# A change to a kernel

A Trainium2 kernel in raw Bass. Each change is traced through the code before it is run; then its result is given, and at the end why.

## The inputs

From the reference program:

~~~python
kernel_name = 'mk_cond_seq_d4_seqx_r8_0c1cfa'
~~~

The reference program's inputs, by name, type and shape:

~~~text
x: float32 [2, 512, 128]
cond_1024: float32 [2, 128]
fside_1x1xSxS_0: float32 [1, 1, 512, 512]
L0_cond_norm_g: float32 [128]
L0_cond_norm_b: float32 [128]
L0_cond_Wq: float32 [128, 128]
L0_cond_bq: float32 [128]
L0_cond_Wk: float32 [128, 128]
L0_cond_bk: float32 [128]
L0_cond_Wv: float32 [128, 128]
L0_cond_bv: float32 [128]
L0_cond_emb_W: float32 [128, 256]
L0_cond_emb_b: float32 [256]
L0_cond_sn_g: float32 [128]
L0_cond_sn_b: float32 [128]
L0_cond_out_W: float32 [128, 128]
L0_cond_out_b: float32 [128]
L1_cond_ada_w: float32 [128, 768]
L1_cond_ada_b: float32 [768]
L1_cond_ssm_w1: float32 [128, 128]
L1_cond_ssm_b1: float32 [128]
L1_cond_ssm_w2: float32 [128, 128]
L1_cond_ssm_b2: float32 [128]
L1_cond_ff_w1: float32 [128, 256]
L1_cond_ff_b1: float32 [256]
L1_cond_ff_w2: float32 [256, 128]
L1_cond_ff_b2: float32 [128]
L2_cond_norm1_g: float32 [128]
L2_cond_norm1_b: float32 [128]
L2_cond_Wq: float32 [128, 128]
L2_cond_Wk: float32 [128, 128]
L2_cond_Wv: float32 [128, 128]
L2_cond_Wo: float32 [128, 128]
L2_cond_norm2_g: float32 [128]
L2_cond_norm2_b: float32 [128]
L2_cond_W1: float32 [128, 512]
L2_cond_W2: float32 [512, 128]
L2_cond_ada_W: float32 [128, 768]
L2_cond_ada_b: float32 [768]
L3_cond_qkv_w: float32 [384, 128]
L3_cond_q_bias: float32 [128]
L3_cond_v_bias: float32 [128]
L3_cond_scale_mul: float32 [1, 16, 1, 1]
L3_cond_proj_w: float32 [128, 128]
L3_cond_proj_b: float32 [128]
L3_cond_fc1_w: float32 [512, 128]
L3_cond_fc1_b: float32 [512]
L3_cond_fc2_w: float32 [128, 512]
L3_cond_fc2_b: float32 [128]
L3_cond_ada_w: float32 [768, 128]
L3_cond_ada_b: float32 [768]
~~~

## The kernel

This version passes the check below. Parts that the changes do not touch are left out, as marked.

~~~python
from contextlib import ExitStack
import numpy as np
import concourse.bass as bass
from concourse import mybir
ALU = mybir.AluOpType
ACT = mybir.ActivationFunctionType
AX = mybir.AxisListType
F32 = mybir.dt.float32
F32R = mybir.dt.float32r
P = 128
B, T, H, DH = 2, 512, 16, 8
TT = T // P
HG = 4
NG = B * H // HG
NE = NG * HG * TT
GB = H // HG
SP = 32
ROLES = 4
SHIFT_ROLE = 3
RING = 3
LN_SCALE, ROOT_LN_SCALE = 2.0 ** 16, 2.0 ** 8
NPROB = 16
BOUND, BIAS_RANGE = 60.0, 80.0
BANKS = 3
LAG = 26
LN_EPS = [1e-5, 1e-5, 1e-6, 1e-6, 1e-5, 1e-5, 1e-6, 1e-6]
NLN = len(LN_EPS)
LN_STATE = [0, None, 1, 2, 3, 4, 5, 6]
SHIFTED = (0, 4, 6)
NMOD = 20
NUP = 7
NO_BIAS = (3, 4)
W_LOADS = [
    [("ones", 128), ("center", 128), ("cond", 2), ("scales", 16), ("vec", 100), ("mod0", 256), ("ident", 128), ("blocks", 128), ("l0_q", 128),
     ("l0_k", 128), ("l0_v", 128), ("l0_bq", 128), ("l0_bv", 128), ("l0_o", 128)],
    [("mod", 18 * 128), ("l1_a", 128), ("l1_b", 128), ("l1_c", 256), ("l1_d", 256)],
    [("cos", 512), ("sin", 512), ("qcos", 512), ("qsin", 512), ("l2_q", 128), ("l2_qr", 128), ("l2_k", 128),
     ("l2_kr", 128), ("l2_v", 128), ("l2_o", 512), ("sumsel", HG), ("sumwide", 128), ("l2_a", 512), ("l2_b", 512)],
    [("l3_q", 128), ("l3_k", 128), ("l3_v", 128), ("l3_bv", 128), ("l3_o", 512), ("l3_a", 512), ("l3_b", 512)],
]
NHID = 11
VEC = {}
_at = 0
for _name, _n in [("modb", NMOD), ("g", 2 * NLN), ("b", 2 * NLN), ("outb", 2 * NUP), ("eps", NLN), ("bk", 1),
                  ("hidden", NHID), ("l3_bq", 1), ("scale", 1)]:
    VEC[_name] = _at
    _at += _n
NVEC = 100
MLPS = [
    (2, 1, "l1_a", "l1_b", 0, ACT.Gelu, 1),
    (3, 2, "l1_c", "l1_d", 1, ACT.Gelu_apprx_tanh, 2),
    (5, 4, "l2_a", "l2_b", 3, ACT.Gelu, 4),
    (7, 4, "l3_a", "l3_b", 7, ACT.Gelu_apprx_tanh, 6),
]
MLPS_BLOCKS = {m[2]: m[1] for m in MLPS}
def build(nc, xT, loads, bias_q, bias_k, rows_q, rows_k, out):
    ctx = ExitStack()
    with ctx:
        def sb(name, shape, dt=F32):
            return ctx.enter_context(nc.sbuf_tensor(name, shape, dt))
        def sem(name):
            return ctx.enter_context(nc.semaphore(name))
        wt, load_of = {}, {}
        tiles = []
        for n, cols in enumerate(W_LOADS):
            tile = sb(f"weights{n}", [P, sum(c for _, c in cols)])
            tiles.append(tile)
            at = 0
            for name, c in cols:
                wt[name] = tile[:, at:at + c]
                load_of[name] = n
                at += c
        vec = wt["vec"]
        ones, center_w, ident, blocks, sumsel = wt["ones"], wt["center"], wt["ident"], wt["blocks"], wt["sumsel"]
        state = [sb(f"state{k}", [P, B, T]) for k in range(2)]
        state_b = sb("state_b", [P, B, T])
# ... lines 77 to 83 left out
        silc = sb("silc", [P, 2])
        mods = sb("mods", [P, NMOD, B])
        scale1 = sb("scale1", [P, NLN - 1, B])
        ln_a = sb("ln_a", [P, NLN, B])
        ln_t = sb("ln_t", [P, NLN - 1, B])
        ln_b = sb("ln_b", [P, NLN, B])
        hid_b = sb("hid_b", [P, NHID, B])
        gate = sb("gate", [P, NUP, B])
        gate_b = sb("gate_b", [P, NUP, B])
        qs = sb("qs", [P, B, T])
        qd = hid[:, 0]
        qe = hid[:, 1]
        qp = hid[:, 2]
        qmx = sb("qmx", [P, B, TT * H])
        qsum = sb("qsum", [P, B, TT * H])
        kmx = sb("kmx", [P, B, 4])
        ke = hid[:, 3]
        ktok = lnv
        vtok = sq
        qT = rstd
        ysb = qs
        silh = xc
        qh = [hid[:, t].bitcast(F32R) for t in range(2)]
        ql = [hid[:, 2 + t].bitcast(F32R) for t in range(2)]
        vx = sb("vx", [P, NG, TT, HG, SP])
        qg = [sb(f"qg{u}", [P, T], F32R) for u in range(RING)]
        kg = [sb(f"kg{u}", [P, HG, T], F32R) for u in range(RING)]
        diag = sb("diag", [P, T])
        mx = [sb(f"mx{u}", [P, TT * HG]) for u in range(2)]
        nmx = [sb(f"nmx{u}", [P, TT, 2, HG], F32R) for u in range(2)]
        mrow = [sb(f"mrow{u}", [HG * 2, T], F32R) for u in range(2)]
        prob = [sb(f"prob{n}", [P, 2, T]) for n in range(NPROB // 2)]
        osb = [sb(f"osb{u}", [P, T]) for u in range(2)]
        inv = [sb(f"inv{u}", [P, TT * HG]) for u in range(2)]
        onorm = hid[:, :, :, :].rearrange("p a b t -> p (a b) t")
        junk = [sb(f"junk{n}", [P, T]) for n in range(2)]
        ctxm = junk[0][:, 0:B * P].rearrange("p (b n) -> p b n", b=B)
        bq_sb = wt["mod"][:, 0:TT * T].rearrange("p (q n) -> p q n", q=TT)
        bk_all = sb("bias_k", [P, TT, T])
        bk_sb = [bk_all[:, t, :] for t in range(TT)]
        qmul = sb("qmul", [P, 3])
        flag = sb("flag", [1, 1], mybir.dt.int32)
        smax = sb("smax", [1, 3])
        bmax = sb("bmax", [P, TT])
        bmin = sb("bmin", [P, TT])
        brange = sb("brange", [P, TT])
        over = sb("over", [P, 1])
        over_all = sb("over_all", [P, 1])
        scratch = {(a, t): nc.dram_tensor(f"split_{t}{a}", [NG * HG * DH, ROLES, T], F32).ap()
                   for a in range(2) for t in "qk"}
        ps = ctx.enter_context(nc.psum_tensor("ps", [P, 8, T], F32))
        ld_x = [sem(f"ld_x{b}") for b in range(B)]
        ld_w = [sem(f"ld_w{n}") for n in range(len(W_LOADS))]
        ld_bq, ld_bk = sem("ld_bias_q"), sem("ld_bias_k")
        s_silc, s_modmm, s_mod, s_modok = sem("silu_cond"), sem("mod_products"), sem("mod_steps"), sem("mods_ready")
        s_x, s_xb = sem("x_ready"), sem("x_plus_bias")
        s_xc, s_sq, s_var, s_lnv, s_rstd, s_xnn, s_ln = (
            sem(n) for n in ("ln_centered", "ln_square", "ln_var", "ln_log", "ln_rstd", "ln_scaled", "ln_out"))
        s_hbmm, s_hb = sem("hidden_bias_products"), sem("hidden_bias")
        s_m1, s_hid, s_m2 = sem("mlp_first"), sem("mlp_hidden"), sem("mlp_second")
        s_q0, s_k0, s_v0 = sem("l0_q"), sem("l0_k"), sem("l0_v")
        s_qstep, s_qd, s_qe, s_qp = sem("l0_q_steps"), sem("l0_q_shifted"), sem("l0_q_exp"), sem("l0_q_probs")
        s_kstep, s_kb, s_ke = sem("l0_k_steps"), sem("l0_k_shift"), sem("l0_k_exp")
        s_vtok, s_ktT, s_ktok, s_ctx, s_ctxm, s_qTp, s_qT, s_y, s_ysb, s_silh, s_o0 = (
            sem(n) for n in ("l0_v_ready", "l0_k_turned", "l0_k_tokens", "l0_ctx", "l0_ctx_ready", "l0_q_turned",
                             "l0_q_features", "l0_y", "l0_y_ready", "l0_silu", "l0_out"))
        s_rows = sem("rows_written")
        s_ones, s_qmul = sem("ones_rows"), sem("scale_clipped")
        att = []
        for a in range(3):
            att.append({n: sem(f"{n}{a}") for n in (
                "stage0", "stage1", "stage2", "b_raw", "b_exp", "pv", "o_copied", "o_spread",
                "o_norm") + (("bias_exp", "dv_biased", "gp_biased", "o_sum", "o_inv") if a == 2 else
                             ("mrow_in0", "mrow_in1", "a_score", "a_max", "nm_hi", "nm_lo", "m_turned", "m_row", "o_log", "o_rec"))})
            if a == 1:
                att[a]["b_score"] = sem("b_score1")
            if a < 2:
                att[a] |= {n: sem(f"{n}{a}") for n in (
                    "qkv", "rot", "qsum", "hi", "lo", "split_w0", "split_w1", "split_w2", "v_mm", "v_ready", "proj", "t1", "t2", "qf",
                    "nrm", "q_scale", "ln")}
        BOUNDED = 2
        s_flag0, s_over, s_flag, s_bmax, s_bshift, s_bdiag, s_bspread, s_bks = (
            sem(n) for n in ("flag_steps", "over_bounds_summed", "flag", "bias_max", "bias_shifted", "bias_diag",
                             "bias_shift_spread", "bias_k_shifted"))
        s_out = sem("out_written")
        def w(name, a=0, n=P):
            return wt[name][:, a:a + n]
        def prob_of(e):
            return prob[e % NPROB // 2][:, e % 2, :]
        def out_bank(v, i):
            return 6 + i % 2 if v == BOUNDED else 6
        def turn_bank(v, i):
            return 6 + i % 2 if v == BOUNDED else 7
        def v1(name, k=0):
            return vec[:, VEC[name] + k:VEC[name] + k + 1]
        def x_ready(eng, k, b):
            if k == 0:
                eng.wait_ge(ld_x[b], 16)
            else:
                eng.wait_ge(s_x, 2 * (k - 1) + b + 1)
        def loaded(eng, name):
            eng.wait_ge(ld_w[load_of[name]], 16)
        def nth(n, b):
            return 2 * n + b + 1
        def by_bound(eng, program):
            eng.wait_ge(s_flag, 1)
            unbounded = eng.value_load(flag[0:1, 0:1], min_val=0, max_val=1)
            with eng.If(unbounded == 0):
                program(BOUNDED)
            with eng.Else():
                program(1)
# ... lines 195 to 201 left out
        def _(sp):
# ... lines 203 to 213 left out
            for a in range(2):
                s = att[a]
                def send(piece):
                    b, rows = ((0, slice(0, SP)), (0, slice(SP, P)), (1, slice(0, P)))[piece]
                    count = rows.stop - rows.start
                    done = att[a][f"split_w{piece}"]
                    for t in range(2):
                        dst = scratch[a, "qk"[t]][b * P + rows.start:b * P + rows.stop]
                        sp.wait_ge(att[a]["hi"], 2 * b + t + 1)
                        sp.dma_start((dst[:, 0:2, :], dst[:, 0:3:2, :])[t],
                                     qh[t][rows, b, :].bitcast(F32).unsqueeze(1).to_broadcast([count, 2, T])).then_inc(done, 16)
                        sp.wait_ge(att[a]["lo"], 2 * b + t + 1)
                        sp.dma_start(dst[:, 2 - t, :], ql[t][rows, b, :].bitcast(F32)).then_inc(done, 16)
                def groups(v):
                    s = att[v]
                    def stage(i):
                        if i >= RING:
                            sp.wait_ge(s["b_raw"], 16 * (i - RING + 1))
                        if i in (0, 1, GB):
                            sp.wait_ge(att[a][f"split_w{(0, 1, GB).index(i)}"], 16 * 4)
                        done = s[f"stage{i % RING}"]
                        sp.dma_start(qg[i % RING][:].bitcast(F32),
                                     scratch[a, "q"][i * SP:(i + 1) * SP].rearrange("d r n -> (d r) n")).then_inc(done, 16)
                        for j in range(HG):
                            rows = slice(SP * j, SP * (j + 1))
                            sp.dma_start(kg[i % RING][rows, j, :].bitcast(F32), scratch[a, "k"][(i * HG + j) * DH:(i * HG + j + 1) * DH].rearrange("d r n -> (d r) n")
                                         ).then_inc(done, 16)
                    def stage_m(i):
                        sp.wait_ge(s["m_row"], i + 1)
                        for t in range(2):
                            sp.dma_start(qg[i % RING][SHIFT_ROLE + ROLES * t::SP, :].bitcast(F32),
                                         mrow[i % 2][t * HG:(t + 1) * HG, :].bitcast(F32)).then_inc(s[f"mrow_in{i % 2}"], 16)
                    stage(0)
                    send(1)
                    stage(1)
                    send(2)
                    if v != BOUNDED:
                        stage_m(0)
                    for i in range(NG):
                        if i + 2 < NG:
                            stage(i + 2)
                        if v != BOUNDED and i + 1 < NG:
                            stage_m(i + 1)
                send(0)
                sp.wait_ge(s_rows, 64)
                if a == 0:
                    sp.wait_ge(s_ones, RING)
                    groups(0)
                else:
                    by_bound(sp, groups)
            for b in range(B):
                x_ready(sp, NUP, b)
                sp.dma_start(out[:, b, :], state[NUP % 2][:, b, :]).then_inc(s_out, 16)
            sp.wait_ge(s_out, 16 * B)
        @block.tensor
        def _(pe):
            mm = nc.tensor.matmul
            def center(n, b):
                if LN_STATE[n] is None:
                    pe.wait_ge(s_ysb, b + 1)
                    src = ysb
                else:
                    x_ready(pe, LN_STATE[n], b)
                    src = state[LN_STATE[n] % 2]
                mm(ps[:, b, :], center_w, src[:, b, :], start=True, stop=True).then_inc(s_xc, 1)
            def variance(n, b):
                pe.wait_ge(s_sq, nth(n, b))
                mm(ps[:, 2 + b, :], ones, sq[:, b, :], start=True, stop=True).then_inc(s_var, 1)
            def norm(n):
                for b in range(B):
                    center(n, b)
                for b in range(B):
                    variance(n, b)
            def mlp_first(m, b, j):
                n, nb, w1 = MLPS[m][0:3]
                c = b * nb + j
                if j == 0:
                    pe.wait_ge(s_ln, nth(n, b))
                if c >= 4:
                    pe.wait_ge(s_hid, mlp_base[m] + c - 3)
                mm(ps[:, 4 + c % 4, :], w(w1, j * P), xm[:, b, :], start=True, stop=True).then_inc(s_m1, 1)
            def mlp_second(m):
                _, nb, _, w2, _, _, _ = MLPS[m]
                def term(b, j):
                    pe.wait_ge(s_hid, mlp_base[m] + b * nb + j + 1)
                    return mm(ps[:, b, :], w(w2, j * P), hid[:, j, b, :], start=(j == 0), stop=(j == nb - 1))
                return term
            def branch_and_norm(terms, term, done, n, following=None):
                for j in range(terms):
                    last = term(0, j)
                last.then_inc(done, 1)
                for j in range(terms):
                    if j == 1 and n is not None:
                        center(n, 0)
                    if j == 2 and n is not None:
                        variance(n, 0)
                    last = term(1, j)
                last.then_inc(done, 1)
                if n is None:
                    return
                if terms == 1:
                    center(n, 0)
                if terms == 2:
                    variance(n, 0)
                center(n, 1)
                if terms == 1:
                    variance(n, 0)
                if following is not None:
                    mlp_first(following, 0, 0)
                variance(n, 1)
            def mlp(m, n, begun=0, following=None):
                nb = MLPS[m][1]
                for c in range(begun, 2 * nb):
                    mlp_first(m, c // nb, c % nb)
                branch_and_norm(nb, mlp_second(m), s_m2, n, following)
            def attention(a):
                s = att[a]
                def softmax(v):
                    s = att[v]
                    ring = 2 * BANKS if v == BOUNDED else BANKS
                    def a_block(n):
                        i, qt, j = n // 16, n % 16 // 4, n % 4
                        if n % 16 == 0:
                            pe.wait_ge(s[f"stage{i % RING}"], (1 + HG) * 16 * (i // RING + 1))
                        if n >= BANKS:
                            pe.wait_ge(s["a_max"], n - BANKS + 1)
                        mm(ps[:, BANKS + n % BANKS, :], qg[i % RING][:, qt * P:(qt + 1) * P], kg[i % RING][:, j, :],
                           start=True, stop=True).then_inc(s["a_score"], 1)
                    def turn_max(i):
                        pe.wait_ge(s["nm_lo"], i + 1)
                        if i >= 1:
                            pe.wait_ge(s["m_row"], i)
                        if i >= 3:
                            pe.wait_ge(s["o_log"], i - 2)
                        for qt in range(TT):
                            last = nc.tensor.transpose(ps[0:2 * HG, 7, qt * P:(qt + 1) * P],
                                                       nmx[i % 2][:, qt, :, :].rearrange("p t j -> p (t j)").bitcast(F32),
                                                       ident)
                        last.then_inc(s["m_turned"], 1)
                    def score(e):
                        i, kt, j = e // 16, e % 16 // 4, e % 4
                        if e % 16 == 0:
                            if v == BOUNDED:
                                pe.wait_ge(s[f"stage{i % RING}"], (1 + HG) * 16 * (i // RING + 1))
                            else:
                                pe.wait_ge(s[f"mrow_in{i % 2}"], 32 * (i // 2 + 1))
                        if e >= ring:
                            pe.wait_ge(s["b_exp"], e - ring + 1)
                        mm(ps[:, e % ring, :], kg[i % RING][:, j, kt * P:(kt + 1) * P], qg[i % RING][:],
                           start=True, stop=True).then_inc(s["b_raw"], 1)
                    def values(n):
                        i, kt = n // TT, n % TT
# ... lines 366 to 376 left out
                        for j in range(HG):
                            last = mm(ps[SP * j:SP * (j + 1), out_bank(v, i), :], vx[:, i, kt, j, :], prob_of(4 * n + j),
                                      start=(kt == 0), stop=(kt == TT - 1))
                        last.then_inc(s["pv"], 1)
                    def turn_sums(i):
                        pe.wait_ge(s["o_copied"], i + 1)
                        for qt in range(TT):
                            last = mm(ps[:, turn_bank(v, i), qt * HG:(qt + 1) * HG], osb[i % 2][:, qt * P:(qt + 1) * P], sumsel,
                                      start=True, stop=True)
                        last.then_inc(s["o_sum"], 1)
                    def spread_sums(i):
                        pe.wait_ge(s["o_copied"], i + 1)
                        if i >= 1:
                            pe.wait_ge(s["o_log"], i)
                        pe.wait_ge(s["m_row"], min(i + 3, NG))
                        mm(ps[:, 7, :], wt["sumwide"], osb[i % 2][:], start=True, stop=True).then_inc(s["o_spread"], 1)
                    def spread(i):
                        pe.wait_ge(s["o_inv"], i + 1)
                        for qt in range(TT):
                            for j in range(HG):
                                wide = inv[i % 2][:, qt * HG + j:qt * HG + j + 1].to_broadcast([P, SP])
                                last = mm(ps[SP * j:SP * (j + 1), turn_bank(v, i), qt * P:(qt + 1) * P], wide, ident, start=True, stop=True)
                        last.then_inc(s["o_spread"], 1)
                    pe.wait_ge(att[a]["rot"], (8, 2)[a])
                    pe.wait_ge(att[a]["qf"], 4)
                    pe.wait_ge(att[a]["v_ready"], B * TT)
                    if v != BOUNDED:
                        for n in range(LAG):
                            if n == 20:
                                turn_max(0)
                            a_block(n)
                    back = 13 if v == BOUNDED else ring + 3
                    for e in range(NE + back - 2):
                        i = e // 16
                        if e < NE:
                            score(e)
                        if v != BOUNDED and e + LAG < NE:
                            a_block(e + LAG)
                        if e >= back and (e - back) % 4 == 0:
                            values((e - back) // 4)
                        if v != BOUNDED and e % 16 == 9 and i + 1 < NG:
                            turn_max(i + 1)
                        if v == 0 and e == NE - 8:
                            pe.wait_ge(s_bdiag, TT)
                            mm(ps[:, BANKS, :], ones, diag[:], start=True, stop=True).then_inc(s_bspread, 1)
                            pe.wait_ge(s_flag0, 3)
                            mm(ps[:, BANKS + 1, 0:1], ones, over_all[:], start=True, stop=True).then_inc(s_over, 1)
                        if v != BOUNDED and e % 16 == 13 and 1 <= i < NG:
                            spread_sums(i - 1)
                        if v == BOUNDED and e % 16 == 3 and 2 <= i:
                            turn_sums(i - 2)
                        if v == BOUNDED and e % 16 == 7 and 2 <= i:
                            spread(i - 2)
                    if v == BOUNDED:
                        turn_sums(NG - 1)
                        spread(NG - 1)
                    else:
                        spread_sums(NG - 1)
                    def project(b, g):
                        pe.wait_ge(s["o_norm"], b * GB + g + 1)
                        return mm(ps[:, b, :], w(("l2_o", "l3_o")[a], g * P), onorm[:, b * GB + g, :],
                                  start=(g == 0), stop=(g == GB - 1))
                    branch_and_norm(GB, project, att[a]["proj"], (5, 7)[a], following=(2, 3)[a])
                if a == 0:
                    for b in range(B):
                        pe.wait_ge(s_ln, nth(4, b))
                        if b == 0:
                            loaded(pe, "l2_q")
                        for n, name in enumerate(("l2_q", "l2_qr", "l2_k", "l2_kr")):
                            if b:
                                pe.wait_ge(s["rot"], n + 1)
                            mm(ps[:, 4 + n, :], w(name), xm[:, b, :], start=True, stop=True).then_inc(s["qkv"], 1)
                        for t in range(TT):
                            last = mm(ps[:, b, t * P:(t + 1) * P], xm[:, b, t * P:(t + 1) * P], w("l2_v"),
                                      start=True, stop=True)
                        last.then_inc(s["v_mm"], 1)
                else:
                    for b in range(B):
                        pe.wait_ge(s_ln, nth(6, b))
                        for n, name in enumerate(("l3_q", "l3_k")):
                            mm(ps[:, 4 + 2 * b + n, :], w(name), xm[:, b, :], start=True, stop=True).then_inc(s["qkv"], 1)
                        for t in range(TT):
                            last = mm(ps[:, b, t * P:(t + 1) * P], xm[:, b, t * P:(t + 1) * P], w("l3_v"),
                                      start=True, stop=True)
                        last.then_inc(s["v_mm"], 1)
                        for n in range(2 * b, 2 * b + 2):
                            pe.wait_ge(s["t1"], n + 1)
                            if n >= 2:
                                pe.wait_ge(s["t2"], n - 1)
                            mm(ps[:, 2 + n % 2, :], blocks, (xc, sq)[n % 2][:, n // 2, :],
                               start=True, stop=True).then_inc(s["qsum"], 1)
                if a == 0:
                    softmax(0)
                else:
                    by_bound(pe, softmax)
            loaded(pe, "ones")
            pe.wait_ge(s_silc, 1)
            norm(0)
            for b in range(B):
                pe.wait_ge(s_ln, nth(0, b))
                for t in range(TT):
                    last = mm(ps[:, 4 + b, t * P:(t + 1) * P], xm[:, b, t * P:(t + 1) * P], w("l0_q"), start=True, stop=True)
                last.then_inc(s_q0, 1)
                for t in range(TT):
                    last = mm(ps[:, b, t * P:(t + 1) * P], xm[:, b, t * P:(t + 1) * P], w("l0_v"), start=True, stop=True)
                last.then_inc(s_v0, 1)
                mm(ps[:, 2 + b, :], w("l0_k"), xm[:, b, :], start=True, stop=True).then_inc(s_k0, 1)
            for j in range(NMOD):
                if j == 2:
                    loaded(pe, "mod")
                wj = w("mod0", j * P) if j < 2 else w("mod", (j - 2) * P)
                last = mm(ps[:, 7, 2 * j:2 * j + 2], wj, silc[:], start=True, stop=True)
            last.then_inc(s_modmm, 1)
            pe.wait_ge(s_mod, 1)
            for b in range(B):
                pe.wait_ge(s_ke, b + 1)
                for t in range(TT):
                    last = nc.tensor.transpose(ps[:, 6 + b, t * P:(t + 1) * P], ke[:, b, t * P:(t + 1) * P], ident)
                last.then_inc(s_ktT, 1)
            for b in range(B):
                pe.wait_ge(s_ktok, b + 1)
                pe.wait_ge(s_vtok, b + 1)
                for t in range(TT):
                    last = mm(ps[:, b, 0:P], ktok[:, b, t * P:(t + 1) * P], vtok[:, b, t * P:(t + 1) * P],
                              start=(t == 0), stop=(t == TT - 1))
                last.then_inc(s_ctx, 1)
            for b in range(B):
                pe.wait_ge(s_qp, b + 1)
                for t in range(TT):
                    last = nc.tensor.transpose(ps[:, 4 + b, t * P:(t + 1) * P], qp[:, b, t * P:(t + 1) * P], ident)
                last.then_inc(s_qTp, 1)
            for b in range(B):
                pe.wait_ge(s_qT, b + 1)
                pe.wait_ge(s_ctxm, b + 1)
                mm(ps[:, 2 + b, :], ctxm[:, b, :], qT[:, b, :], start=True, stop=True).then_inc(s_y, 1)
            norm(1)
            pe.wait_ge(s_modok, 6)
            for n, _, w1, _, first, _, _ in MLPS:
                loaded(pe, w1)
                for j in range(MLPS_BLOCKS[w1]):
                    c = first + j
                    last = mm(ps[:, 7, 2 * c:2 * c + 2], w(w1, j * P), ln_b[:, n, :], start=True, stop=True)
            last.then_inc(s_hbmm, 1)
            def l0_out(b, _):
                pe.wait_ge(s_silh, b + 1)
                return mm(ps[:, b, :], w("l0_o"), silh[:, b, :], start=True, stop=True)
            branch_and_norm(1, l0_out, s_o0, 2)
            mlp(0, 3)
            mlp(1, 4)
            attention(0)
            mlp(2, 6, begun=1)
            loaded(pe, "l3_q")
            attention(1)
            mlp(3, None, begun=1)
        @block.vector
        def _(dv):
            V = nc.vector
            def norm(n, b):
                dv.wait_ge(s_rstd, nth(n, b))
                dv.wait_ge(s_xc, nth(n, b))
                if n in SHIFTED:
                    V.scalar_tensor_tensor(out=xn[:, b, :], in0=ps[:, b, :], scalar=ln_a[:, n, b:b + 1],
                                           in1=rstd[:, b, :], op0=ALU.mult, op1=ALU.mult).then_inc(s_xnn, 1)
                    dv.wait_ge(s_xnn, nth(SHIFTED.index(n), b))
                    V.tensor_scalar(xm[:, b, :], xn[:, b, :], ln_b[:, n, b:b + 1], None, ALU.add).then_inc(s_ln, 1)
                else:
                    V.scalar_tensor_tensor(out=xm[:, b, :], in0=ps[:, b, :], scalar=ln_a[:, n, b:b + 1],
                                           in1=rstd[:, b, :], op0=ALU.mult, op1=ALU.mult).then_inc(s_ln, 1)
            def update(k, b, ready, base):
                dv.wait_ge(ready, base + b + 1)
                if k in NO_BIAS:
                    x_ready(dv, k, b)
                    src = state[k % 2]
                else:
                    dv.wait_ge(s_xb, [0, 1, 2, None, None, 3, 4][k] * 2 + b + 1)
                    src = state_b
                V.scalar_tensor_tensor(out=state[(k + 1) % 2][:, b, :], in0=ps[:, b, :], scalar=gate[:, k, b:b + 1],
                                       in1=src[:, b, :], op0=ALU.mult, op1=ALU.add).then_inc(s_x, 1)
            def update_and_norm(k, ready, base, n):
                for b in range(B):
                    update(k, b, ready, base)
                for b in range(B):
                    if n is not None:
                        norm(n, b)
            def split_pair(s, b, t, src, ready, count):
                dv.wait_ge(ready, count)
                dv.wait_ge(s["hi"], 2 * b + t + 1)
                V.tensor_tensor(ql[t][:, b, :], src, qh[t][:, b, :].bitcast(F32), ALU.subtract).then_inc(s["lo"], 1)
            def attention(a):
                s = att[a]
                if a == 0:
                    for b in range(B):
                        for t in range(2):
                            dst = xn[:, b, :] if t == 0 else junk[b][:]
                            for n in range(2 * t, 2 * t + 2):
                                name, turned = (("qcos", xc), ("qsin", sq), ("cos", lnv), ("sin", rstd))[n]
                                dv.wait_ge(s["qkv"], 4 * b + n + 1)
                                V.tensor_tensor(turned[:, b, :], ps[:, 4 + n, :], wt[name], ALU.mult).then_inc(s["rot"], 1)
                            dv.wait_ge(s["rot"], 4 * b + 2 * t + 2)
# ... lines 576 to 580 left out
                    def values(b):
                        dv.wait_ge(s["v_mm"], b + 1)
                        if b == 0:
                            dv.wait_ge(att[0]["pv"], NE // HG)
                        for t in range(TT):
                            V.tensor_tensor(vx[:, b * GB:(b + 1) * GB, t, :, 0:DH],
                                            ps[:, b, t * P:(t + 1) * P].rearrange("p (g j d) -> p g j d", g=GB, j=HG),
                                            wt["l3_bv"].rearrange("p (g j d) -> p g j d", g=GB, j=HG),
                                            ALU.add).then_inc(s["v_ready"], 1)
# ... lines 590 to 610 left out
                def softmax(v):
                    s = att[v]
                    def maximum(n):
                        i, c = n // 16, n % 16
                        dv.wait_ge(s["a_score"], n + 1)
                        dst = mx[i % 2][:, c:c + 1]
                        bank = ps[:, BANKS + n % BANKS, :]
                        if v == 0:
                            V.tensor_reduce(dst, bank, AX.X, ALU.max).then_inc(s["a_max"], 1)
                        else:
                            if n >= 2:
                                dv.wait_ge(s["a_max"], n - 1)
                            V.tensor_tensor_reduce(junk[n % 2][:], bank, bq_sb[:, c // 4, :], 1.0, -3e38,
                                                   ALU.add, ALU.max, dst).then_inc(s["a_max"], 1)
                        if c == 15:
# ... lines 626 to 634 left out
                    def invert(i):
                        dv.wait_ge(s["o_sum"], i + 1)
                        if i >= 2:
                            dv.wait_ge(s["o_spread"], i - 1)
                        V.reciprocal(inv[i % 2][:], ps[:, turn_bank(v, i), 0:TT * HG]).then_inc(s["o_inv"], 1)
                    def normalise(i):
                        if v == BOUNDED:
                            dv.wait_ge(s["o_spread"], i + 1)
                            by = ps[:, turn_bank(v, i), :]
                        else:
                            dv.wait_ge(s["o_rec"], i + 1)
                            by = rstd[:, i % 2, :]
                        V.tensor_tensor(onorm[:, i, :], osb[i % 2][:], by, ALU.mult).then_inc(s["o_norm"], 1)
                    def add_bias(e):
                        bank = ps[:, e % BANKS, :]
                        dv.wait_ge(s["b_raw"], e + 1)
                        V.tensor_tensor(bank, bank, bk_sb[e % 16 // 4], ALU.add).then_inc(s["b_score"], 1)
                    if v != BOUNDED:
                        for n in range(NE):
# ... lines 654 to 690 left out
                    softmax(0)
                else:
                    by_bound(dv, softmax)
            def bias_maxima():
                dv.wait_ge(ld_bq, 16)
                V.tensor_reduce(bmax[:], bq_sb, AX.X, ALU.max).then_inc(s_bmax, 1)
                dv.wait_ge(s_bmax, 1)
                for t in range(TT):
                    V.tensor_scalar(diag[:, t * P:(t + 1) * P], ident, bmax[:, t:t + 1], float(P),
                                    ALU.mult, ALU.mult).then_inc(s_bdiag, 1)
            def bias_range():
                V.tensor_reduce(bmin[:], bq_sb, AX.X, ALU.min).then_inc(s_bmax, 1)
                dv.wait_ge(s_bmax, 2)
                V.tensor_tensor(brange[:], bmax[:], bmin[:], ALU.subtract).then_inc(s_bmax, 1)
                dv.wait_ge(s_bmax, 3)
                V.tensor_reduce(over[:], brange[:], AX.X, ALU.max).then_inc(s_bmax, 1)
                dv.wait_ge(s_bmax, 4)
                V.tensor_scalar(over_all[:], over[:], BIAS_RANGE, None, ALU.is_gt).then_inc(s_flag0, 1)
            def bias_shift():
                for t in range(TT):
                    V.tensor_scalar(bq_sb[:, t, :], bq_sb[:, t, :], bmax[:, t:t + 1], None,
                                    ALU.subtract).then_inc(s_bshift, 1)
                dv.wait_ge(s_bspread, 1)
                dv.wait_ge(ld_bk, 16)
                for t in range(TT):
                    V.tensor_tensor(bk_sb[t], bk_sb[t], ps[:, BANKS, :], ALU.subtract).then_inc(s_bks, 1)
                dv.wait_ge(s_over, 1)
                V.tensor_tensor(smax[:, 2:3], ps[0:1, BANKS + 1, 0:1], smax[:, 1:2], ALU.add).then_inc(s_flag0, 1)
                dv.wait_ge(s_flag0, 4)
                V.tensor_scalar(flag[:], smax[:, 2:3], 0.0, None, ALU.is_gt).then_inc(s_flag, 1)
            dv.wait_ge(ld_w[0], 16)
            V.tensor_reduce(smax[:, 0:1], wt["scales"][0:1, :], AX.X, ALU.max).then_inc(s_flag0, 1)
            dv.wait_ge(s_flag0, 1)
            V.tensor_scalar(smax[:, 1:2], smax[:, 0:1], float(np.log(BOUND)), None, ALU.is_gt).then_inc(s_flag0, 1)
            dv.wait_ge(ld_w[0], 16)
            V.tensor_copy(ln_a[:, 0, :], vec[:, VEC["g"]:VEC["g"] + 2]).then_inc(s_modok, 1)
            V.tensor_copy(ln_b[:, 0, :], vec[:, VEC["b"]:VEC["b"] + 2]).then_inc(s_modok, 1)
            V.tensor_copy(gate[:, 0, :], wt["cond"]).then_inc(s_modok, 1)
            dv.wait_ge(s_modok, 2)
            for b in range(B):
                norm(0, b)
            for b in range(B):
                dv.wait_ge(s_k0, b + 1)
                V.tensor_reduce(kmx[:, b, 0:1], ps[:, 2 + b, :], AX.X, ALU.max).then_inc(s_kstep, 1)
                dv.wait_ge(s_kstep, 2 * b + 1)
                V.tensor_tensor(kmx[:, b, 1:2], kmx[:, b, 0:1], v1("bk"), ALU.add).then_inc(s_kstep, 1)
                dv.wait_ge(s_kstep, 2 * b + 2)
                V.tensor_tensor(kmx[:, b, 2:3], v1("bk"), kmx[:, b, 1:2], ALU.subtract).then_inc(s_kb, 1)
            h8 = "p (h d) -> p h d"
            for b in range(B):
                dv.wait_ge(s_q0, b + 1)
                V.tensor_tensor(qs[:, b, :].rearrange("p (t n) -> p t n", t=TT),
                                ps[:, 4 + b, :].rearrange("p (t n) -> p t n", t=TT),
                                wt["l0_bq"].unsqueeze(1).to_broadcast([P, TT, P]), ALU.add).then_inc(s_qstep, 1)
                dv.wait_ge(s_qstep, 2 * b + 1)
                V.tensor_reduce(qmx[:, b, :], qs[:, b, :].rearrange(h8, d=DH), AX.X, ALU.max).then_inc(s_qstep, 1)
                dv.wait_ge(s_qstep, 2 * b + 2)
                V.tensor_tensor(qd[:, b, :].rearrange(h8, d=DH), qs[:, b, :].rearrange(h8, d=DH),
                                qmx[:, b, :].unsqueeze(2).to_broadcast([P, TT * H, DH]), ALU.subtract).then_inc(s_qd, 1)
            dv.wait_ge(s_modmm, 1)
            V.tensor_tensor(mods[:], ps[:, 7, 0:2 * NMOD].rearrange("p (m b) -> p m b", b=B),
                            vec[:, VEC["modb"]:VEC["modb"] + NMOD].unsqueeze(2).to_broadcast([P, NMOD, B]),
                            ALU.add).then_inc(s_mod, 1)
            dv.wait_ge(s_mod, 1)
            V.tensor_scalar(scale1[:], mods[:, 0:7, :], 1.0, None, ALU.add).then_inc(s_mod, 1)
            V.tensor_copy(gate[:, 1:NUP, :], mods[:, 14:20, :]).then_inc(s_mod, 1)
            dv.wait_ge(s_mod, 3)
            V.tensor_tensor(ln_a[:, 1:NLN, :], scale1[:],
                            vec[:, VEC["g"] + 2:VEC["g"] + 2 * NLN].rearrange("p (n b) -> p n b", b=B),
                            ALU.mult).then_inc(s_modok, 1)
            V.tensor_tensor(ln_t[:], scale1[:], vec[:, VEC["b"] + 2:VEC["b"] + 2 * NLN].rearrange("p (n b) -> p n b", b=B),
                            ALU.mult).then_inc(s_mod, 1)
            dv.wait_ge(s_modok, 3)
            V.tensor_tensor(gate_b[:], gate[:], vec[:, VEC["outb"]:VEC["outb"] + 2 * NUP].rearrange("p (n b) -> p n b", b=B),
                            ALU.mult).then_inc(s_modok, 1)
            dv.wait_ge(s_mod, 4)
            V.tensor_tensor(ln_b[:, 1:NLN, :], ln_t[:], mods[:, 7:14, :], ALU.add).then_inc(s_modok, 1)
            for b in range(B):
                dv.wait_ge(s_v0, b + 1)
                dv.wait_ge(s_var, nth(0, b))
                V.tensor_tensor(vtok[:, b, :].rearrange("p (t n) -> p t n", t=TT),
                                ps[:, b, :].rearrange("p (t n) -> p t n", t=TT),
                                wt["l0_bv"].unsqueeze(1).to_broadcast([P, TT, P]), ALU.add).then_inc(s_vtok, 1)
# ... lines 774 to 781 left out
            for b in range(B):
# ... lines 783 to 785 left out
                dv.wait_ge(s_ctx, b + 1)
                V.scalar_tensor_tensor(out=ctxm[:, b, :], in0=ps[:, b, 0:P], scalar=kmx[:, b, 0:1], in1=blocks,
                                       op0=ALU.mult, op1=ALU.mult).then_inc(s_ctxm, 1)
            for b in range(B):
# ... lines 790 to 795 left out
            V.tensor_tensor(hid_b[:], ps[:, 7, 0:2 * NHID].rearrange("p (c b) -> p c b", b=B),
                            vec[:, VEC["hidden"]:VEC["hidden"] + NHID].unsqueeze(2).to_broadcast([P, NHID, B]),
                            ALU.add).then_inc(s_hb, 1)
            update_and_norm(0, s_o0, 0, 2)
# ... lines 800 to 808 left out
        def _(act):
            A = nc.scalar.activation
            def log_exp_table():
                nc.scalar.preload_act_table_set("natural_log_exp_and_others")
            def norm(n, terms=1):
                log_exp_table()
                def square(b):
                    act.wait_ge(s_xc, nth(n, b))
                    A(sq[:, b, :], ps[:, b, :], ACT.Square).then_inc(s_sq, 1)
                square(0)
                if terms == 1:
                    square(1)
                for b in range(B):
                    if terms > 1 and b == 1:
                        square(1)
                    act.wait_ge(s_var, nth(n, b))
                    A(lnv[:, b, :], ps[:, 2 + b, :], ACT.Ln, bias=v1("eps", n)).then_inc(s_lnv, 1)
                    act.wait_ge(s_lnv, nth(n, b))
                    A(rstd[:, b, :], lnv[:, b, :], ACT.Exp, scale=-0.5).then_inc(s_rstd, 1)
            def mlp(m):
                _, nb, _, _, bias, func, _ = MLPS[m]
                base = mlp_base[m]
                if m == 0:
                    act.wait_ge(s_hb, 1)
                for b in range(B):
                    for j in range(nb):
                        act.wait_ge(s_m1, base + b * nb + j + 1)
                        A(hid[:, j, b, :], ps[:, 4 + (b * nb + j) % 4, :], func,
                          bias=hid_b[:, bias + j, b:b + 1]).then_inc(s_hid, 1)
            def attention(a):
# ... lines 839 to 869 left out
                def softmax(v):
                    s = att[v]
                    ring = 2 * BANKS if v == BOUNDED else BANKS
                    def m_row(i):
                        act.wait_ge(s["m_turned"], i + 1)
                        if i >= 2:
                            act.wait_ge(s[f"mrow_in{i % 2}"], 32 * (i // 2))
                        A(mrow[i % 2][:], ps[0:2 * HG, 7, :], ACT.Copy).then_inc(s["m_row"], 1)
                    def copy_o(i):
                        act.wait_ge(s["pv"], TT * (i + 1))
                        if i >= 2:
                            act.wait_ge(s["o_norm"], i - 1)
                        A(osb[i % 2][:], ps[:, out_bank(v, i), :], ACT.Copy).then_inc(s["o_copied"], 1)
                    def invert(i):
                        act.wait_ge(s["o_spread"], i + 1)
                        A(lnv[:, i % 2, :], ps[:, 7, :], ACT.Ln).then_inc(s["o_log"], 1)
                        act.wait_ge(s["o_log"], i + 1)
                        if i >= 2:
                            act.wait_ge(s["o_norm"], i - 1)
                        A(rstd[:, i % 2, :], lnv[:, i % 2, :], ACT.Exp, scale=-1.0).then_inc(s["o_rec"], 1)
                    if v != BOUNDED:
                        m_row(0)
                    if v == BOUNDED:
                        for t in range(TT):
                            act.wait_ge(s_bks, t + 1)
                            A(bk_sb[t], bk_sb[t], ACT.Exp).then_inc(s["bias_exp"], 1)
                        for n in range(NE // 2):
                            i, c = n // 8, n % 8
                            act.wait_ge(s["b_raw"], 2 * n + 2)
                            if 2 * n >= NPROB:
                                act.wait_ge(s["pv"], (2 * n - NPROB) // 4 + 1)
                            A(prob[n % (NPROB // 2)][:], ps[:, 2 * n % ring:2 * n % ring + 2, :],
                              ACT.Exp).then_inc(s["b_exp"], 2)
                            if c == 5 and i >= 1:
                                copy_o(i - 1)
                    else:
                        for e in range(NE):
                            i = e // 16
                            if v == 1:
                                act.wait_ge(s["b_score"], e + 1)
                            else:
                                act.wait_ge(s["b_raw"], e + 1)
                            if e >= NPROB:
                                act.wait_ge(s["pv"], (e - NPROB) // 4 + 1)
                            A(prob_of(e), ps[:, e % ring, :], ACT.Exp).then_inc(s["b_exp"], 1)
                            if e % 16 == 4 and i >= 1:
                                copy_o(i - 1)
                            if e % 16 == 8 and i + 1 < NG:
                                m_row(i + 1)
                            if e % 16 == 13 and i >= 1:
                                invert(i - 1)
                    copy_o(NG - 1)
                    if v != BOUNDED:
                        invert(NG - 1)
                if a == 0:
                    softmax(0)
                else:
                    by_bound(act, softmax)
            loaded(act, "cond")
            A(silc[:], wt["cond"], ACT.Silu).then_inc(s_silc, 1)
            norm(0)
            for b in range(B):
# ... lines 932 to 961 left out
        def _(gp):
            G = nc.gpsimd
            for u in range(RING):
                G.memset(kg[u][:].bitcast(F32), 0.0).then_inc(s_ones, 1)
            G.memset(vx[:, :, :, :, DH:DH + 1], 1.0).then_inc(s_ones, 1)
            G.memset(vx[:, :, :, :, DH + 1:SP], 0.0).then_inc(s_ones, 1)
            gp.wait_ge(ld_w[0], 16)
            G.tensor_scalar(qmul[:, 0:1], v1("scale"), float(np.log(100.0)), None, ALU.min).then_inc(s_qmul, 1)
            def biased(k):
                for b in range(B):
                    x_ready(gp, k, b)
                    G.tensor_scalar(state_b[:, b, :], state[k % 2][:, b, :], gate_b[:, k, b:b + 1], None,
                                    ALU.add).then_inc(s_xb, 1)
            def attention(a):
                s = att[a]
                def softmax(v):
                    s = att[v]
                    if v == BOUNDED:
                        gp.wait_ge(s["bias_exp"], TT)
                        for n in range(NE // HG):
                            i, kt = n // TT, n % TT
                            gp.wait_ge(s["b_exp"], 4 * n + 4)
                            G.tensor_tensor(prob_of(4 * n + 3), prob_of(4 * n + 3), bk_sb[kt],
                                            ALU.mult).then_inc(s["gp_biased"], 1)
                if a == 1:
                    by_bound(gp, softmax)
            gp.wait_ge(s_modok, 6)
            biased(0)
            biased(1)
            biased(2)
            attention(0)
            biased(5)
            attention(1)
            biased(6)
def kernel(**inputs):
# ... lines 997 to 1000 left out
    def strips(w):
        o = np.zeros((GB, HG, SP, P), f)
        o[:, :, :DH] = w.reshape(GB, HG, DH, P)
        return o.reshape(GB, P, P).transpose(1, 0, 2).reshape(P, GB * P)
    def blocked(w):
        return w.reshape(-1, P, w.shape[1]).transpose(1, 0, 2).reshape(P, -1)
# ... lines 1007 to 1011 left out
    cos, sin = np.tile(cos, (H, 1)), np.tile(sin, (H, 1))
# ... lines 1013 to 1023 left out
    modb = np.stack([Bm[l][j] for l, j in order], 1)
    one, zero = np.ones(P, f), np.zeros(P, f)
    def twice(cols):
        return np.stack([c for c in cols for _ in range(B)], 1)
    vec = np.zeros((P, NVEC), f)
    def put(name, cols):
        cols = cols.reshape(P, -1)
        vec[:, VEC[name]:VEC[name] + cols.shape[1]] = cols
    put("modb", modb)
    put("g", twice([d["L0_cond_norm_g"], d["L0_cond_sn_g"], one, one, d["L2_cond_norm1_g"], d["L2_cond_norm2_g"], one, one]))
# ... lines 1034 to 1036 left out
    put("eps", np.tile(np.array(LN_EPS, f), (P, 1)))
# ... lines 1038 to 1042 left out
    def wide(row):
        return np.tile(row[None], (P, 1))
    blk = np.kron(np.eye(H, dtype=f), np.ones((DH, DH), f))
    sel = np.zeros((P, HG), f)
    for j in range(HG):
        sel[SP * j + DH, j] = 1
    qkv = d["L3_cond_qkv_w"].T
    parts = {
        "ones": np.full((P, P), 1.0 / P, f), "center": np.eye(P, dtype=f) - f(1.0 / P), "cond": d["cond_1024"].T, "scales": wide(d["L3_cond_scale_mul"].reshape(H)), "vec": vec, "mod0": mod[:, 0:2].reshape(P, -1),
        "mod": mod[:, 2:].reshape(P, -1), "ident": np.eye(P, dtype=f), "blocks": blk, "sumsel": sel, "sumwide": np.repeat(sel, SP, 1),
        "l0_q": d["L0_cond_Wq"], "l0_k": d["L0_cond_Wk"], "l0_v": d["L0_cond_Wv"], "l0_bq": wide(d["L0_cond_bq"]),
        "l0_bv": wide(d["L0_cond_bv"]), "l0_o": d["L0_cond_out_W"],
        "l1_a": d["L1_cond_ssm_w1"], "l1_b": d["L1_cond_ssm_w2"], "l1_c": d["L1_cond_ff_w1"], "l1_d": blocked(d["L1_cond_ff_w2"]),
# ... lines 1056 to 1068 left out
    arrays["rows_k"] = np.tile((np.arange(DH) < 2).astype(f)[None, :, None], (NG * HG, 1, T)).reshape(-1, T)
    nc = bacc.Bacc("TRN2", target_bir_lowering=False, num_devices=1)
    ap = {n: nc.dram_tensor(n, a.shape, F32, kind="ExternalInput").ap() for n, a in arrays.items()}
    out = nc.dram_tensor("outT", [P, B, T], F32, kind="ExternalOutput").ap()
# ... lines 1073 to 1077 left out
~~~

## The check

Each version is built for the chip and then run in the instruction-level simulator with its race detector on. The run must end, and the outputs must be finite and agree with the reference within bounds. A version can fail by a data race, a semaphore race, a deadlock, NaN or inf, wrong values, a read of memory that it has not written, or a refusal by the build. The simulator fills memory that was never written with NaN and refuses most reads of bytes that still belong to an earlier tile.

## Change 1, to the kernel above

~~~diff
--- before.py
+++ after.py
@@ -19,6 +19,7 @@
 SHIFT_ROLE = 3
 RING = 3
 LN_SCALE, ROOT_LN_SCALE = 2.0 ** 16, 2.0 ** 8
+WARM = (8, 0, 4)
 NPROB = 16
 BOUND, BIAS_RANGE = 60.0, 80.0
 BANKS = 3
@@ -31,7 +32,8 @@
 NUP = 7
 NO_BIAS = (3, 4)
 W_LOADS = [
-    [("ones", 128), ("center", 128), ("cond", 2), ("scales", 16), ("vec", 100), ("mod0", 256), ("ident", 128), ("blocks", 128), ("l0_q", 128),
+    [("ones", 128), ("center", 128), ("cond", 2), ("scales", 16), ("vec", 100)],
+    [("mod0", 256), ("ident", 128), ("blocks", 128), ("l0_q", 128),
      ("l0_k", 128), ("l0_v", 128), ("l0_bq", 128), ("l0_bv", 128), ("l0_o", 128)],
     [("mod", 18 * 128), ("l1_a", 128), ("l1_b", 128), ("l1_c", 256), ("l1_d", 256)],
     [("cos", 512), ("sin", 512), ("qcos", 512), ("qsin", 512), ("l2_q", 128), ("l2_qr", 128), ("l2_k", 128),
@@ -122,6 +124,7 @@
         bk_all = sb("bias_k", [P, TT, T])
         bk_sb = [bk_all[:, t, :] for t in range(TT)]
         qmul = sb("qmul", [P, 3])
+        warm = sb("warm", [P, T], mybir.dt.bfloat16)
         flag = sb("flag", [1, 1], mybir.dt.int32)
         smax = sb("smax", [1, 3])
         bmax = sb("bmax", [P, TT])
@@ -148,6 +151,7 @@
             sem(n) for n in ("l0_v_ready", "l0_k_turned", "l0_k_tokens", "l0_ctx", "l0_ctx_ready", "l0_q_turned",
                              "l0_q_features", "l0_y", "l0_y_ready", "l0_silu", "l0_out"))
         s_rows = sem("rows_written")
+        s_warm = sem("warm_zeros")
         s_ones, s_qmul = sem("ones_rows"), sem("scale_clipped")
         att = []
         for a in range(3):
@@ -268,6 +272,9 @@
         @block.tensor
         def _(pe):
             mm = nc.tensor.matmul
+            def keep_warm(count, bank):
+                for _ in range(count):
+                    mm(ps[:, bank, :], warm[:, 0:P], warm[:], start=True, stop=True)
             def center(n, b):
                 if LN_STATE[n] is None:
                     pe.wait_ge(s_ysb, b + 1)
@@ -427,6 +434,7 @@
                             turn_sums(i - 2)
                         if v == BOUNDED and e % 16 == 7 and 2 <= i:
                             spread(i - 2)
+                    keep_warm(WARM[2], 5)
                     if v == BOUNDED:
                         turn_sums(NG - 1)
                         spread(NG - 1)
@@ -469,9 +477,12 @@
                     softmax(0)
                 else:
                     by_bound(pe, softmax)
+            pe.wait_ge(s_warm, 1)
+            keep_warm(WARM[0], 7)
             loaded(pe, "ones")
             pe.wait_ge(s_silc, 1)
             norm(0)
+            loaded(pe, "l0_q")
             for b in range(B):
                 pe.wait_ge(s_ln, nth(0, b))
                 for t in range(TT):
@@ -520,6 +531,7 @@
             def l0_out(b, _):
                 pe.wait_ge(s_silh, b + 1)
                 return mm(ps[:, b, :], w("l0_o"), silh[:, b, :], start=True, stop=True)
+            keep_warm(WARM[1], 2)
             branch_and_norm(1, l0_out, s_o0, 2)
             mlp(0, 3)
             mlp(1, 4)
@@ -531,6 +543,7 @@
         @block.vector
         def _(dv):
             V = nc.vector
+            V.memset(warm[:], 0.0).then_inc(s_warm, 1)
             def norm(n, b):
                 dv.wait_ge(s_rstd, nth(n, b))
                 dv.wait_ge(s_xc, nth(n, b))
@@ -729,6 +742,7 @@
             dv.wait_ge(s_modok, 2)
             for b in range(B):
                 norm(0, b)
+            loaded(dv, "l0_bq")
             for b in range(B):
                 dv.wait_ge(s_k0, b + 1)
                 V.tensor_reduce(kmx[:, b, 0:1], ps[:, 2 + b, :], AX.X, ALU.max).then_inc(s_kstep, 1)
~~~

### Trace

1. The diff, in order.
   - `WARM = (8, 0, 4)`: counts for three `keep_warm` calls.
   - `W_LOADS`: the first entry becomes two. Load 0 is ones, center, cond, scales, vec. Load 1 is mod0, ident, blocks and the l0 names. The later loads shift to 2, 3, 4.
   - `warm`: an SBUF tensor, [128, 512] bf16.
   - `s_warm`: a new semaphore.
   - `keep_warm(count, bank)`: `warm[:, 0:P]` against `warm[:]` into one PSUM bank.
   - End of the PE softmax: `keep_warm(WARM[2], 5)`, 4 matmuls into bank 5.
   - PE start: wait on `s_warm`, then 8 matmuls into bank 7. After `norm(0)`, `loaded(pe, "l0_q")`.
   - Before `branch_and_norm(1, l0_out, ...)`: `keep_warm(WARM[1], 2)`, 0 matmuls.
   - Vector start: memset of `warm`, incrementing `s_warm`. After `norm(0, b)`, `loaded(dv, "l0_bq")`.

2. Operand legality. The moving operand is 128x512 and the stationary one 128x128, both bf16 in SBUF at partition 0. The output is 512 fp32, which is 2 KiB. The Trainium skill's page "PSUM — Partial Sum Buffer" limits one matmul to one bank of 512 fp32 columns, so each output exactly fills its bank. K is 128 on both operands. Zeros times zeros give finite zeros.

3. Who writes `warm`? `V.memset(warm[:], 0.0).then_inc(s_warm, 1)` is the vector engine's first instruction and covers all 512 columns. PE's `pe.wait_ge(s_warm, 1)` stands before the first `keep_warm`. The increment is on the memset itself, there is only one, and nothing else writes the tensor. The later calls follow that wait on PE.

4. Space. Weight columns: 374 + 1280 + 3072 + 4356 + 2048 = 11130, or 44520 B, and splitting the first tile does not change the sum. The printed large tensors are state 8192, state_b 4096, qs 4096, vx 16384, qg 6144, kg 24576, diag 2048, mrow 4096, prob 32768, osb 4096, junk 4096, bias_k 8192, qmx and qsum 1024, for 119808 B. Small ones are about 1240 B. The names xc, sq, lnv, rstd, xn, xm and hid are declared in left-out lines; from their indexing, six take 4096 B and hid 16384 B, 40960 B in all. The total is about 206.5 KB, and with `warm` about 207.6 KB, against about 212,800 B. That leaves roughly 5.2 KB, although the left-out declarations keep the sum from being exact.

5. Semaphores. The printed ones come to 50 general, 36 + 37 + 14 for `att`, and 9 for flags and output, 146 in all. `s_warm` and one more `ld_w` make 148, below the 256 on the core, of which some are reserved.

6. Does every reader of a load-1 name wait on load 1? On PE, `norm(0)` reads `center_w` and `ones`, both load 0, behind `loaded(pe, "ones")`. The first l0_q matmul follows `loaded(pe, "l0_q")`, and load_of["l0_q"] = 1. mod0, ident, l0_k, l0_v, blocks and l0_o come later on PE, so the same wait covers them.

7. On the vector engine, `ld_w[0]` guards `wt["scales"]`, `vec` and `wt["cond"]`, all still in load 0. `norm(0, b)` reads `ln_a`, `ln_b`, `rstd`, PSUM, and no load-1 column. `wt["l0_bq"]`, `wt["l0_bv"]` and `blocks` are read after `loaded(dv, "l0_bq")`. `bias_maxima` reads `ident`; its call is not printed, but no printed call precedes the new wait.

8. On Activation, `loaded(act, "cond")` is load 0 and covers `v1("eps", 0)`. GpSimd waits on `ld_w[0]` for `v1("scale")`, in vec, load 0. Names of later loads are waited for through `load_of`: "mod" gives 2, "l2_q" 3, "l3_q" 4. The vector reads of cos and l3_bv sit behind PE products whose PE wait uses the shifted index.

9. Could the new wait never be met? The issue of the loads and the packing of the arrays are partly left out. In printed lines, `tiles` and `ld_w` are sized from `W_LOADS`. No printed line ties load 1's DMA to a PE or vector step, so no cycle appears.

10. Bank 7 at the start. 8 matmuls write columns 0..511 with zeros, then the NMOD products write columns 0..39 with `start=True`. The page "TensorE: Matmul & The Clock Gate" states that matmuls start and end in program order. The vector engine reads bank 7 only after `s_modmm`, which is later. No other engine touches bank 7 before that in the printed lines, and no accumulation group is open there.

11. Bank 5 at the end of softmax, BOUNDED. Here ring = 6, NG = 8, NE = 128. Scores hit bank 5 at e = 5, 11, ..., 125. Activation reads banks 4 and 5 at n = 62 for e = 124, 125. Is that read finished before the warm matmuls? Score 127 goes to bank 1 and waits only for b_exp >= 122, so that wait alone does not close it.

12. The value products do. The loop runs to e = 138, and e = 137 calls `values(31)`, reading `prob_of(124)` to `prob_of(127)`. The waits in `values` are left out, but GpSimd multiplies `prob_of(127)` after `gp.wait_ge(s["b_exp"], 128)`, and that product is an input of `values(31)`. The count of 128 needs all 64 increments of 2, including n = 62. Any wait that makes `values(31)` read finished probabilities therefore covers bank 5.

13. Unbounded, v = 0 or 1. Scores use banks 0 to 2 and `a_block` uses 3 to 5. Bank 5 is last filled at n = 125. `a_block(127)` waits for a_max >= 125, which leaves maximum 125 open. But `turn_max(7)` runs at e = 105 with `pe.wait_ge(s["nm_lo"], 8)`, and group 7's row shift depends on maxima 112 to 127. The lines producing nm_lo are left out after `if c == 15:`, the group's last maximum. A middle trip, n = 65 in bank 5, is closed by `a_block(68)` waiting for a_max >= 66.

14. For v = 0, the bias spread goes to bank 3 and the over count to bank 4 at e = 120. The vector engine reads them later in `bias_shift`. Warm matmuls touch bank 5 only, and `start=True` clears bits of that bank only. The output in bank 6 and the sums in bank 7 are untouched, so `copy_o(7)` is safe.

15. After the warm matmuls, `project` uses banks 0 and 1, and center and variance banks 0 to 3. The next bank-5 writer is PE: `mlp_first` with c = 1, or attention(1)'s l3_k product. Each starts its own group, and readers wait for that writer's semaphore. The warm matmuls signal nothing, so no counts shift. The call at WARM[1] = 0 emits nothing.

16. The riskiest access is the bank-5 overwrite at the end of the bounded softmax, closed by the b_exp count of 128 behind `gp_biased` and `values(31)`; unbounded, by `nm_lo` >= 8. The load split is covered by the two new `loaded` lines. What remains open includes left-out load issue and packing. The forecast is a pass.

Verdict before the run: it passes the check (chance of passing: 92 in 100).

### Result

The version passed the check.

## Why change 1 passed

A near version failed with a data race:

~~~text
PsumBankConflict: PSUM bank conflict (core 0): PE WRITE(ps) and the earlier Activation READ(ps) both use PSUM bank 2, partitions 0-31, and nothing orders them: the earlier instruction is Activation instruction #18 and engine PE is only synchronized with Activation instructions through #17.
Prior Instruction I-4471 : ACT Activation wait:S[ln_var]>=3 out=[dt.float32@lnv_set:[[1024, 128], [1, 512]]] in=[dt.float32@ps_set+1024:[[4096, 128], [1, 512]], dt.float32@weights0_set+341:[[374, 128], [1, 1]], 1, 0] func=ActivationFunctionType.Ln  update:S[ln_log]++1
[cut]
~~~

From that version to this one:

~~~diff
--- before.py
+++ after.py
@@ -20,5 +20,5 @@
 RING = 3
 LN_SCALE, ROOT_LN_SCALE = 2.0 ** 16, 2.0 ** 8
-WARM = (8, 4, 4)
+WARM = (8, 0, 4)
 NPROB = 16
 BOUND, BIAS_RANGE = 60.0, 80.0
~~~

The narrowest place is `keep_warm(WARM[1], 2)`, just before `branch_and_norm(1, l0_out, s_o0, 2)`. With `WARM = (8, 0, 4)` its loop emits nothing.

The near version has 4 there, so four matmuls write bank 2. The message shows the earlier reader: an Ln waiting on `ln_var` >= 3 = nth(1, 0), reading `ps_set+1024` (bank 2). Its bias at column 341 of the 374-column load is 274 + 66 + 1, the eps of norm 1. PE had finished `norm(1)`, whose last Activation wait is `s_sq` >= 4 in `variance(1, 1)`. The message puts PE's knowledge at Activation instruction #17 and the Ln at #18. The PE writer is cut from the message, but the four `keep_warm` matmuls are the only accesses that the one-constant diff removes, and no other printed PE write to bank 2 lies between `norm(1)` and the `s_silh` wait. `pe.wait_ge(s_silh, b + 1)` stands inside `l0_out`, after the burst.

In the passing version the next PE write to bank 2 is `variance(2, 0)`, behind `s_silh`, then `center(2, 0)` and `s_sq` >= 5, a later Activation Square.

The deciding rule is in the message and in the Trainium skill's PSUM page: a PE write and an Activation read of one bank and quadrant must be ordered, since the chip raises an error instead of stalling. The bursts in banks 7 and 5 passed in the simulator; the chip was not run.

The trace in hindsight. The forecast was right. For the one place where the near version broke, step 15 decided it: "The call at WARM[1] = 0 emits nothing." That is true and sufficient, though bank 2's pending Ln was not examined; the final step named bank 5 as riskiest.

One detail of step 15 is wrong: the l3_k product of attention(1) is never the next bank-5 writer after a burst. After either softmax that writer is `mlp_first` with c = 1, since `mlp(2, 6, begun=1)` runs before attention(1). The conclusion of the step is unaffected. Recounted: 11130 weight columns, 148 printed semaphores, `values(31)` at e = 137, `turn_max(7)` at e = 105.

Steps 12 and 13 lean on left-out lines, the waits in `values` and the lines making `nm_lo`. Steps 4, 7, 8 and 9 also rest on partly unseen declarations, calls, load issue and packing. The pass settles the doubts about space, load issue and packing, and bank 5 on the path that ran; which `by_bound` branch ran is not printed.

To carry over. When filler matmuls are added to keep TensorE busy, list the last ScalarE and VectorE accesses, reads and writes, to the chosen PSUM bank and find a TensorE wait before the burst that covers them. A wait inside the following function comes too late, and a count of 0 emits no access at all.
